# Chunked retention layer, gated MLP, and feed-forward keeping two of four activations

A Trainium2 kernel in raw Bass, and a series of changes to it. Each change is traced through the code, then its result is given.

Phase one takes 32 chunk steps of 128 rows through a retention layer with a running `state`; `tile2` then takes eight 512-token tiles through a gated MLP of 11 feature blocks, and `tile3` makes 16 turns, eight tiles for each half of the hidden units, in two sets of four blocks. Each operand of `mm3` is split into a high and a low F32R part, and `mm3` adds three products into PSUM. Weight pieces pass through the four slots of `stage`; the scalar engine writes the high part (`w_hi`) and the vector engine the low part (`w_lo`). In `tile3` the vector engine forms `hh`, `top_two` keeps two values of four by magnitude, and `add_down` adds the down products from banks 0 to 3 into `res`. The five engines run separate streams, ordered only by counting semaphores.

## The inputs

The reference program's inputs, by name, type and shape:

~~~text
L0_attn_hidden_states: float32 [4, 1024, 512]
L0_attn_attn_norm_w: float32 [512]
L0_attn_q_w: float32 [512, 512]
L0_attn_k_w: float32 [512, 512]
L0_attn_v_w: float32 [512, 1024]
L0_attn_g_w: float32 [512, 1024]
L0_attn_o_w: float32 [1024, 512]
L0_attn_gnorm_w: float32 [128]
L0_attn_mlp_norm_w: float32 [512]
L0_attn_gate_w: float32 [512, 2816]
L0_attn_down_w: float32 [1408, 512]
L0_ffn_w_gate: float32 [512, 2048]
L0_ffn_w_up: float32 [512, 2048]
L0_ffn_w_down: float32 [2048, 512]
~~~

## The kernel

This version passes the check below. Parts that the changes do not touch are left out, as marked.

~~~python
from contextlib import ExitStack
import concourse.bass as bass
from concourse import mybir
F32 = mybir.dt.float32
F32R = mybir.dt.float32r
BF16 = mybir.dt.bfloat16
ALU = mybir.AluOpType
ACT = mybir.ActivationFunctionType
AX_X = mybir.AxisListType.X
P = 128
B, L, D = 4, 1024, 512
H, DK, DV = 8, 64, 128
KC = D // P
CH = L // P
STEPS = B * CH
PAIRS = H // 2
INTER = 1408
FT = INTER // P
TOK = 512
SUB = TOK // P
TILES = B * L // TOK
HID = 2048
HALVES = 2
SETS = HID // HALVES // (4 * P)
LN_EPS, RMS_EPS = 1e-5, 1e-6
PIECE = 1024
NP1 = 16
NP2 = FT + (FT + 1) // 2
NP3 = 6 * SETS
KEPT = NP3
Q0, K0, V0, G0, O0 = 0, 2, 4, 8, 12
SLOTS = 4
COS, SIN, DEC, GAM, MASK, IDN, NCONST = 0, 512, 1024, 1040, 1552, 1680, 1808
def build_program(nc, x, attn_norm_w, q_w, k_w, v_w, g_w, o_w, gnorm_w, mlp_norm_w, gate_w, down_w,
# ... lines 35 to 38 left out
    x2_dram = nc.dram_tensor("x2_dram", (B * L, D), F32, kind="Internal").ap()
    y_dram = nc.dram_tensor("y_dram", (B * L, D), F32, kind="Internal").ap()
    z_dram = nc.dram_tensor("z_dram", (B * L, D), F32, kind="Internal").ap()
# ... lines 42 to 44 left out
    with ExitStack() as ctx:
        def sem(name):
            return ctx.enter_context(nc.semaphore(name))
        def sb(stack, name, shape, dt=F32):
            return stack.enter_context(nc.sbuf_tensor(name, shape, dt))
        ps = ctx.enter_context(nc.psum_tensor("ps", [P, 8, 512], F32))
        stage = sb(ctx, "stage", [P, SLOTS, PIECE])
        idn = sb(ctx, "idn", [P, P])
        norms = sb(ctx, "norms", [P, 2 * KC + 1])
        ssq = sb(ctx, "ssq", [P, SUB])
        sme = sb(ctx, "sme", [P, SUB])
        srs = sb(ctx, "srs", [P, SUB])
        st3 = sb(ctx, "st3", [P, SUB, 6])
        mv3 = sb(ctx, "mv3", [P, SUB, 2])
        ve3 = sb(ctx, "ve3", [P, SUB])
        rs3 = sb(ctx, "rs3", [P, SUB])
        pool_c = sb(ctx, "pool_c", [P, 3, 8])
        ident = idn[:]
        Wh = sb(ctx, "Wh", [P, KEPT, PIECE], F32R)
        Wl = sb(ctx, "Wl", [P, KEPT, PIECE], F32R)
        with ExitStack() as c1:
            tab = sb(c1, "tab", [P, IDN])
            hTh = sb(c1, "hTh", [P, KC, P], F32R)
            hTl = sb(c1, "hTl", [P, KC, P], F32R)
            xt = sb(c1, "xt", [P, D])
# ... lines 70 to 91 left out
            h = rs_flat[:, 0:D]
        x2t = sb(ctx, "x2t", [P, SUB, D])
        h2 = sb(ctx, "h2", [P, SUB, D])
        res = sb(ctx, "res", [P, SUB, D])
        h2Th = sb(ctx, "h2Th", [P, KC, TOK], F32R)
        h2Tl = sb(ctx, "h2Tl", [P, KC, TOK], F32R)
        sg2 = sb(ctx, "sg2", [P, 2, TOK])
        with ExitStack() as c2:
            W2h = sb(c2, "W2h", [P, 2 * (NP2 - KEPT) - FT % 2, PIECE // 2], F32R)
            W2l = sb(c2, "W2l", [P, 2 * (NP2 - KEPT) - FT % 2, PIECE // 2], F32R)
            u2 = sb(c2, "u2", [P, 2, TOK])
            u2h = sb(c2, "u2h", [P, 2, TOK], F32R)
            u2l = sb(c2, "u2l", [P, 2, TOK], F32R)
        with ExitStack() as c3:
            hh = sb(c3, "hh", [P, 4, TOK])
            ab = sb(c3, "ab", [P, 4, TOK])
            cmp = sb(c3, "cmp", [P, 6, TOK], BF16)
            win = sb(c3, "win", [P, 4, TOK], BF16)
            u3h = sb(c3, "u3h", [P, 4, TOK], F32R)
            u3l = sb(c3, "u3l", [P, 4, TOK], F32R)
        consts_in = sem("consts_in")
        pool_c_set = sem("pool_c_set")
        staged = [sem(f"staged{i}") for i in range(SLOTS)]
        w_hi = sem("w_hi")
        w_lo = sem("w_lo")
        x_in = sem("x_in")
        stat = sem("stat")
        mean_var = sem("mean_var")
        nrm_chain = sem("nrm_chain")
        rstd_ok = sem("rstd_ok")
# ... lines 122 to 197 left out
        def place(phase, at, lo, width):
            if at < KEPT:
                return Wh[:, at, lo:lo + width], Wl[:, at, lo:lo + width]
            two = (W1h, W1l) if phase == 1 else (W2h, W2l)
            if phase == 1:
                return tuple(w[:, at - KEPT, lo:lo + width] for w in two)
            half, lo = 2 * (at - KEPT) + lo // 512, lo % 512
            if width <= 512:
                return tuple(w[:, half, lo:lo + width] for w in two)
            return tuple(w[:, half:half + 2].rearrange("p a n -> p (a n)") for w in two)
        def rows2(w, j, cols=slice(None)):
            return w.rearrange("(a p) n -> p a n", p=P)[:, 2 * j:2 * j + 2, cols]
        def pieces():
# ... lines 211 to 238 left out
        PIECES = list(pieces())
        ENDS = [NP1, NP1 + NP2, NP1 + NP2 + NP3, NP1 + NP2 + 2 * NP3]
# ... lines 241 to 243 left out
        def need(eng, s, n):
            if not isinstance(n, int) or n > 0:
                eng.wait_ge(s, n)
        def load_pieces(eng, first, end):
            for n in range(first, end):
                need(eng, w_lo, n - SLOTS + 1)
                for col, src in PIECES[n][0]:
                    width = src.shape[1] * src.shape[2]
                    dst = stage[:, n % SLOTS, col:col + width].rearrange("p (a n) -> p a n", a=src.shape[1])
                    eng.dma_start(dst, src).then_inc(staged[n % SLOTS], 16)
        def split_pieces(eng, first, end, hi):
            for n in range(first, end):
                loads, parts, phase, at = PIECES[n]
                raw = stage[:, n % SLOTS]
                eng.wait_ge(staged[n % SLOTS], 16 * loads_before[n])
                if not hi:
                    eng.wait_ge(w_hi, n + 1)
                if parts == "group":
                    for a in range(2):
                        src = raw[:, 512 * a:512 * a + 512].rearrange("p (g r) -> p r g", r=4)
                        dh, dl = (w.rearrange("p (r g) -> p r g", r=4) for w in place(phase, at, 512 * a, 512))
                        if hi:
                            ins = eng.copy(dh, src)
                        else:
                            ins = eng.tensor_tensor(dl, src, dh.bitcast(F32), ALU.subtract)
                else:
                    for col, width, norm in parts:
                        scale = norms[:, norm:norm + 1] if norm is not None else 1.0
                        src = raw[:, col:col + width]
                        dh, dl = place(phase, at, col, width)
                        if phase == 2 and at < FT:
                            src = raw.rearrange("p (g n) -> p g n", g=2)[:, :, col:col + width]
                            dh, dl = (w.rearrange("p (g n) -> p g n", g=2)[:, :, col:col + width]
                                      for w in place(phase, at, 0, PIECE))
                        if hi:
                            ins = eng.activation(dh, src, ACT.Copy, scale=scale)
                        else:
                            ins = eng.scalar_tensor_tensor(out=dl, in0=src, scalar=scale, in1=dh.bitcast(F32),
                                                           op0=ALU.mult, op1=ALU.subtract)
                ins.then_inc(w_hi if hi else w_lo, 1)
        def mm3(pe, dst, lh, ll, rh, rl, start, stop):
            pe.matmul(dst, lh, rh, start=start, stop=False)
            pe.matmul(dst, lh, rl, start=False, stop=False)
            return pe.matmul(dst, ll, rh, start=False, stop=stop)
        def row_tile(t):
            return (t % B) * CH + t // B
        def due2(f):
            upto = lambda f: min(NP2, 3 * (f + 2) // 2 + 3)
            return NP1 + (upto(f - 1) if f else 4), NP1 + max(upto(f), 4)
        def h2T_banks(t):
            return (7, 4, 5, 6) if isinstance(t, int) and t == 0 else (6, 7, 4, 5)
        t1 = TILES
        NEW = range(ENDS[2], ENDS[3])
        SCHEDULE3 = [((0,), dict(first=True)), ((1, t1 - 1), {}),
                     ((t1 - 1,), dict(fresh=[None] * 4 + list(NEW[0:4]))),
                     ((t1,), dict(fresh=NEW[4:12])),
                     ((t1 + 1, 2 * t1 - 1), {}), ((2 * t1 - 1,), dict(last=True))]
        def run3(eng, tile, turns, how):
            if len(turns) == 1:
                tile(turns[0], **how)
            else:
                with eng.Fori(*turns) as t:
                    tile(t, **how)
        def tile_at(a, i):
            return a[bass.ds(i, 1)].rearrange("a p s d -> p (a s) d")
        block = ctx.enter_context(nc.Block())
        @block.sync
        def _(sp):
# ... lines 312 to 324 left out
            def row_at(a, t):
                return a[bass.ds(row_tile(t), 1)].rearrange("a p d -> p (a d)")
            def load_x(t):
                sp.wait_ge(x1_ok, t)
                sp.dma_start(xt[:], row_at(x_rows, t)).then_inc(x_in, 16)
            def store_x2(t):
                sp.wait_ge(x2_ok, t + 1)
                sp.dma_start(row_at(x2_rows, t), x2).then_inc(x2_out, 16)
            with sp.Fori(0, STEPS - 3) as t:
# ... lines 334 to 336 left out
            for t in range(STEPS - 3, STEPS - 1):
                sp.wait_ge(x2_ok, t + 1)
                sp.dma_start(x2_rows[row_tile(t)], x2).then_inc(x2_out, 16)
            sp.wait_ge(o_ps, STEPS)
            sp.dma_start(x2t[:], x2_tiles[0]).then_inc(x2t_in, 16)
            sp.dma_start(res[:], x_tiles[0]).then_inc(xres_in, 16)
            sp.wait_ge(x2_ok, STEPS)
            sp.dma_start(x2_rows[row_tile(STEPS - 1)], x2).then_inc(x2_out, 16)
            load_pieces(sp, NP1 + SLOTS, NP1 + 9)
            sp.wait_ge(res_ok, 1)
            sp.wait_ge(x2_out, 16 * STEPS)
            sp.dma_start(x2t[:], x2_tiles[1]).then_inc(x2t_in, 16)
            load_pieces(sp, NP1 + 9, ENDS[1])
# ... lines 350 to 371 left out
            def fetch_y(t):
                sp.wait_ge(xn_ok, SUB * t)
                sp.dma_start(x2t[:], y_tiles[t % TILES]).then_inc(yt_in, 16)
            def store_sum(t):
                src, dst = (y_tiles, z_tiles) if t < TILES else (z_tiles, out_tiles)
                sp.wait_ge(acc_ok, SUB * (t + 1))
                sp.dma_start(dst[t % TILES], res[:]).then_inc(acc_out, 16)
                sp.wait_ge(acc_out, 16 * (t + 1))
                if t < HALVES * TILES - 1:
                    src = y_tiles if t + 1 < TILES else z_tiles
                    sp.dma_start(res[:], src[(t + 1) % TILES]).then_inc(acc_in, 16)
# ... lines 383 to 403 left out
        def _(pool):
# ... lines 405 to 424 left out
            def head_scalars(t):
                pool.wait_ge(oss_ok, t + 1)
                pool.tensor_tensor(ome[:], oss[:], rms_eps, ALU.add).then_inc(ome_ok, 1)
                pool.wait_ge(ome_ok, t + 1)
                pool.tensor_tensor(ors[:], ome[:], minus_half, ALU.pow).then_inc(ors_ok, 1)
            norm_scalars(0)
            norm_scalars(1)
            head_scalars(0)
            with pool.Fori(1, STEPS - 1) as t:
                norm_scalars(t + 1)
                head_scalars(t)
            head_scalars(STEPS - 1)
            def rms_scalars(t):
                pool.wait_ge(ssq_ok, SUB * t + SUB)
                pool.tensor_tensor(sme[:], ssq[:], rms_eps[:, 0:SUB], ALU.add).then_inc(sme_ok, 1)
                pool.wait_ge(sme_ok, t + 1)
                pool.tensor_tensor(srs[:], sme[:], minus_half[:, 0:SUB], ALU.pow).then_inc(srs_ok, 1)
            def residual(t):
                pool.wait_ge(xres_in, 16 * t + 16)
                pool.wait_ge(x2t_in, 16 * t + 16)
                pool.wait_ge(h2_ok, SUB * t + SUB)
                pool.tensor_tensor(res[:], res[:], x2t[:], ALU.add).then_inc(res_ok, 1)
            rms_scalars(0)
            residual(0)
            with pool.Fori(1, TILES) as t:
                rms_scalars(t)
                residual(t)
            with pool.Fori(0, HALVES * TILES) as t:
                pool.wait_ge(mv3_ok, SUB * t + SUB)
                pool.tensor_tensor(ve3[:], mv3[:, :, 1], ln_eps[:, 0:SUB], ALU.add).then_inc(ve3_ok, 1)
                pool.wait_ge(ve3_ok, t + 1)
                pool.tensor_tensor(rs3[:], ve3[:], minus_half[:, 0:SUB], ALU.pow).then_inc(rs3_ok, 1)
        @block.scalar
        def _(act):
            def make_h(t):
                act.wait_ge(x1_ok, t + 1)
                act.wait_ge(rstd_ok, 2 * t + 2)
                slot = x1[:, t % 2] if isinstance(t, int) else x1[:, bass.ds(t % 2, 1)].rearrange("p a d -> p (a d)")
                act.activation(h, slot, ACT.Copy, scale=nrm[:, 5:6]).then_inc(h_ok, 1)
            def hT_round(t):
                act.wait_ge(hT_ps, t + 1)
                act.copy(hTh[:].rearrange("p k t -> p (k t)"), ps[:, 7]).then_inc(hT_hi, 1)
            def onT_round(t):
                for j in range(2):
                    act.wait_ge(onT_ps, 2 * t + j + 1)
                    act.copy(onTh[:, 4 * j:4 * j + 4].rearrange("p h t -> p (h t)"), ps[:, 4 + j]).then_inc(onT_hi, 1)
            def step(t, first, last):
# ... lines 472 to 475 left out
                if first:
                    split_pieces(act, 8, 11, True)
                act.wait_ge(v_ps, t + 1)
                act.copy(v[:].rearrange("p h e -> p (h e)"), ps[:, 2:4].rearrange("p a n -> p (a n)")).then_inc(v_ok, 1)
                if first:
                    split_pieces(act, 11, 12, True)
                act.wait_ge(qkT_ps, 2 * t + 1)
                qT = ps[:, 0].rearrange("p (r i) -> p r i", r=PAIRS)
# ... lines 484 to 493 left out
                if first:
                    split_pieces(act, 12, 14, True)
                act.wait_ge(g_ps, 2 * t + 2)
                act.activation(sg[:, 4:8].rearrange("p h e -> p (h e)"), ps[:, 5], ACT.Silu).then_inc(sg_ok, 1)
# ... lines 498 to 502 left out
            act.wait_ge(consts_in, 80)
            split_pieces(act, 0, 2, True)
            make_h(0)
            hT_round(0)
            split_pieces(act, 2, 8, True)
            step(0, True, False)
            split_pieces(act, 14, NP1, True)
            with act.Fori(1, STEPS - 1) as t:
                step(t, False, False)
            step(STEPS - 1, False, True)
            split_pieces(act, NP1, NP1 + 1, True)
            onT_round(STEPS - 1)
            def square_x2(t):
                act.wait_ge(x2t_in, 16 * t + 16)
                for s in range(SUB):
                    act.activation(h2[:, s], x2t[:, s], ACT.Square, scale=D ** -0.5,
                                   accum_out=ssq[:, s:s + 1]).then_inc(ssq_ok, 1)
            def make_h2(t):
                act.wait_ge(srs_ok, t + 1)
                for s in range(SUB):
                    act.activation(h2[:, s], x2t[:, s], ACT.Copy, scale=srs[:, s:s + 1]).then_inc(h2_ok, 1)
            def h2T_round(t):
                for k, bank in enumerate(h2T_banks(t)):
                    act.wait_ge(h2T_ps, KC * t + k + 1)
                    act.copy(h2Th[:, k], ps[:, bank]).then_inc(h2T_hi, 1)
            def tile2(t, first, last):
                for f in range(FT):
                    act.wait_ge(up2_ps, FT * t + f + 1)
                    act.activation(sg2[:, f % 2], ps[:, 4 + 2 * (f % 2)], ACT.Silu).then_inc(sg2_ok, 1)
                    act.wait_ge(u2_ok, FT * t + f + 1)
                    if f >= 2:
                        act.wait_ge(down2, FT * t + f - 1)
                    act.copy(u2h[:, f % 2], u2[:, f % 2]).then_inc(u2_hi, 1)
                    if first:
                        split_pieces(act, *due2(f), True)
                    if last and f:
                        split_pieces(act, ENDS[1] + f - 1, ENDS[1] + f, True)
                    if not last and f == 5:
                        square_x2(t + 1)
                    if not last and f == 6:
                        make_h2(t + 1)
                if not last:
                    h2T_round(t + 1)
                else:
                    split_pieces(act, ENDS[1] + FT - 1, ENDS[2] - 1, True)
                    h2T_round(TILES)
                    split_pieces(act, ENDS[2] - 1, ENDS[2], True)
            square_x2(0)
            make_h2(0)
            split_pieces(act, NP1 + 1, NP1 + 4, True)
            h2T_round(0)
            tile2(0, True, False)
# ... lines 555 to 557 left out
            def xnT_round(t):
                for k in range(KC):
                    act.wait_ge(h2T_ps, KC * (t + TILES) + k + 1)
                    act.copy(h2Th[:, k], ps[:, 4 + k]).then_inc(h2T_hi, 1)
            def tile3(t, first=False, last=False, fresh=()):
                for s in range(SETS):
                    n = SETS * t + s
                    for m in range(4):
                        act.wait_ge(up3_ps, 4 * n + m + 1)
                        act.activation(sg2[:, m % 2], ps[:, 4 + 2 * (m % 2)], ACT.Silu).then_inc(sg3_ok, 1)
                        act.wait_ge(hh_ok, 4 * n + m + 1)
                        act.activation(ab[:, m], hh[:, m], ACT.Abs).then_inc(ab_ok, 1)
                        if fresh and fresh[4 * s + m] is not None:
                            split_pieces(act, fresh[4 * s + m], fresh[4 * s + m] + 1, True)
                    if s == 1 and not last:
                        xnT_round(t + 1)
                    act.wait_ge(kept, 4 * n + 4)
                    if not (first and s == 0):
                        act.wait_ge(down3, n)
                    act.copy(u3h[:], hh[:]).then_inc(u3_hi, 1)
            for step3 in SCHEDULE3:
                run3(act, tile3, *step3)
        @block.vector
        def _(dve):
            def x1_slot(t):
                return x1[:, t % 2] if isinstance(t, int) else x1[:, bass.ds(t % 2, 1)].rearrange("p a d -> p (a d)")
            def stats(t):
                dve.wait_ge(x_in, 16 * t + 16)
                dve.bn_stats(st[:, 0:6], xt[:]).then_inc(stat, 1)
            def aggregate():
                dve.bn_aggr(mv[:], st[:, 0:6]).then_inc(mean_var, 1)
            def make_x1(t):
                dve.wait_ge(rstd_ok, 2 * t + 1)
                dve.tensor_scalar(x1_slot(t), xt[:], mv[:, 0:1], nrm[:, 1:2], ALU.subtract,
                                  ALU.mult).then_inc(x1_ok, 1)
            def hT_rest(t):
                dve.wait_ge(hT_hi, t + 1)
                dve.tensor_tensor(hTl[:].rearrange("p k t -> p (k t)"), ps[:, 7],
                                  hTh[:].rearrange("p k t -> p (k t)").bitcast(F32), ALU.subtract).then_inc(hT_lo, 1)
            def onT_rest(n):
                for j in range(2):
                    dve.wait_ge(onT_hi, n - 1 + j if isinstance(n, int) else n + (j - 1))
                    dve.tensor_tensor(onTl[:, 4 * j:4 * j + 4].rearrange("p h t -> p (h t)"), ps[:, 4 + j],
                                      onTh[:, 4 * j:4 * j + 4].rearrange("p h t -> p (h t)").bitcast(F32),
                                      ALU.subtract).then_inc(onT_lo, 1)
            def add_residual(t, made):
                dve.wait_ge(qk_ok, made + 1 if made < STEPS else made)
                dve.wait_ge(attn_ps, made)
                dve.tensor_tensor(x2, x1_slot(t), ps[:, 6], ALU.add).then_inc(x2_ok, 1)
            def step(t, first, last):
                prev = t - 1 if isinstance(t, int) else None
                c = t // B
                dve.wait_ge(qk_ps, t + 1)
# ... lines 611 to 663 left out
            def update_state(t):
                b = t % B
                sb_ = state[:, b] if isinstance(t, int) else state[:, bass.ds(b, 1)].rearrange("p a n -> p (a n)")
                dve.wait_ge(u_ps, t + 1)
                dve.tensor_tensor(sb_, sb_, ps[:, 6], ALU.add).then_inc(state_sum, 1)
                dve.wait_ge(state_sum, t + 1)
                dve.tensor_tensor(sb_, sb_, tab[:, GAM:GAM + PAIRS * DV], ALU.mult).then_inc(state_ok, 1)
            def add_residual_prev(t):
                slot = x1[:, bass.ds((t + 1) % 2, 1)].rearrange("p a d -> p (a d)")
                dve.wait_ge(qk_ok, t + 1)
                dve.wait_ge(attn_ps, t)
                dve.tensor_tensor(x2, slot, ps[:, 6], ALU.add).then_inc(x2_ok, 1)
            dve.memset(state[:], 0.0).then_inc(state_ok, 1)
            dve.wait_ge(consts_in, 80)
# ... lines 678 to 680 left out
            make_x1(0)
            split_pieces(dve, 0, 2, False)
            hT_rest(0)
            split_pieces(dve, 2, 8, False)
            dve.wait_ge(state_ok, 1)
            step(0, True, False)
            split_pieces(dve, 14, NP1, False)
            step(1, False, False)
            with dve.Fori(2, STEPS - 1) as t:
                step(t, False, False)
            step(STEPS - 1, False, True)
            split_pieces(dve, NP1, NP1 + 1, False)
            onT_rest(2 * STEPS)
            dve.wait_ge(x2_out, 16 * (STEPS - 1))
            add_residual(STEPS - 1, STEPS)
            def stats3(t):
                dve.wait_ge(yt_in, 16 * t + 16)
                for s in range(SUB):
                    dve.bn_stats(st3[:, s], x2t[:, s]).then_inc(st3_ok, 1)
                dve.wait_ge(st3_ok, SUB * t + SUB)
            def aggregate3():
                for s in range(SUB):
                    dve.bn_aggr(mv3[:, s], st3[:, s]).then_inc(mv3_ok, 1)
            def norm3(t, parts):
                dve.wait_ge(rs3_ok, t + 1)
                for s in parts:
                    dve.tensor_scalar(h2[:, s], x2t[:, s], mv3[:, s, 0:1], rs3[:, s:s + 1], ALU.subtract,
                                      ALU.mult).then_inc(xn_ok, 1)
            def h2T_rest(t):
                for k, bank in enumerate(h2T_banks(t)):
                    dve.wait_ge(h2T_hi, KC * t + k + 1)
                    dve.tensor_tensor(h2Tl[:, k], ps[:, bank], h2Th[:, k].bitcast(F32), ALU.subtract)\
                       .then_inc(h2T_lo, 1)
            def tile2(t, first, last):
                for f in range(FT):
                    dve.wait_ge(sg2_ok, FT * t + f + 1)
                    dve.tensor_tensor(u2[:, f % 2], ps[:, 5 + 2 * (f % 2)], sg2[:, f % 2], ALU.mult)\
                       .then_inc(u2_ok, 1)
                    dve.wait_ge(u2_hi, FT * t + f + 1)
                    dve.tensor_tensor(u2l[:, f % 2], u2[:, f % 2], u2h[:, f % 2].bitcast(F32), ALU.subtract)\
                       .then_inc(u2_lo, 1)
                    if first:
                        split_pieces(dve, *due2(f), False)
                    if last and f:
                        split_pieces(dve, ENDS[1] + f - 1, ENDS[1] + f, False)
                    if last and f == 5:
                        stats3(0)
                    if last and f == 6:
                        aggregate3()
                    if last and f == 7:
                        norm3(0, range(SUB))
                if not last:
                    h2T_rest(t + 1)
                else:
                    split_pieces(dve, ENDS[1] + FT - 1, ENDS[2] - 1, False)
                    h2T_rest(TILES)
                    split_pieces(dve, ENDS[2] - 1, ENDS[2], False)
                dve.wait_ge(down2, FT * t + FT)
                dve.wait_ge(res_ok, t + 1)
                for s in range(SUB):
                    dve.tensor_tensor(res[:, s], res[:, s], ps[:, s], ALU.add).then_inc(y_ok, 1)
            split_pieces(dve, NP1 + 1, NP1 + 4, False)
            h2T_rest(0)
            dve.wait_ge(x2_out, 16 * STEPS)
            tile2(0, True, False)
            with dve.Fori(1, TILES - 1) as t:
                tile2(t, False, False)
            tile2(TILES - 1, False, True)
            def xnT_rest(t):
                for k in range(KC):
                    dve.wait_ge(h2T_hi, KC * (t + TILES) + k + 1)
                    dve.tensor_tensor(h2Tl[:, k], ps[:, 4 + k], h2Th[:, k].bitcast(F32), ALU.subtract)\
                       .then_inc(h2T_lo, 1)
            def top_two(n):
                dve.wait_ge(ab_ok, 4 * n + 4)
                dve.tensor_tensor(cmp[:, 0:2], ab[:, 0:2], ab[:, 2:4], ALU.is_ge).then_inc(cmp_ok, 1)
                dve.tensor_tensor(cmp[:, 2], ab[:, 0], ab[:, 3], ALU.is_ge).then_inc(cmp_ok, 1)
                dve.tensor_tensor(cmp[:, 3], ab[:, 1], ab[:, 2], ALU.is_ge).then_inc(cmp_ok, 1)
                dve.tensor_tensor(cmp[:, 4], ab[:, 0], ab[:, 1], ALU.is_ge).then_inc(cmp_ok, 1)
                dve.tensor_tensor(cmp[:, 5], ab[:, 2], ab[:, 3], ALU.is_ge).then_inc(cmp_ok, 1)
                dve.wait_ge(cmp_ok, 5 * n + 5)
                dve.tensor_tensor(win[:, 0:2], cmp[:, 0:2], cmp[:, 2:4], ALU.add).then_inc(win_ok, 1)
                dve.tensor_tensor(win[:, 2], cmp[:, 0], cmp[:, 3], ALU.add).then_inc(win_ok, 1)
                dve.tensor_tensor(win[:, 3], cmp[:, 1], cmp[:, 2], ALU.add).then_inc(win_ok, 1)
                dve.wait_ge(win_ok, 3 * n + 3)
                for m, other, op in ((0, 4, ALU.add), (1, 4, ALU.subtract), (2, 5, ALU.subtract), (3, 5, ALU.add)):
                    dve.tensor_tensor(win[:, m], win[:, m], cmp[:, other], op).then_inc(win2_ok, 1)
                dve.wait_ge(win2_ok, 4 * n + 4)
                for m, op, bound in ((0, ALU.is_ge, 2.0), (1, ALU.is_ge, 1.0), (2, ALU.is_le, 0.0), (3, ALU.is_le, 1.0)):
                    dve.scalar_tensor_tensor(out=hh[:, m], in0=win[:, m], scalar=bound, in1=hh[:, m], op0=op,
                                             op1=ALU.mult).then_inc(kept, 1)
            def add_down(t, made):
                dve.wait_ge(down3, made)
                dve.wait_ge(acc_in, t)
                for s in range(SUB):
                    dve.tensor_tensor(res[:, s], res[:, s], ps[:, s], ALU.add).then_inc(acc_ok, 1)
            def tile3(t, first=False, last=False, fresh=()):
                for s in range(SETS):
                    n = SETS * t + s
                    need(dve, u3_lo, n)
                    for m in range(4):
                        dve.wait_ge(sg3_ok, 4 * n + m + 1)
                        dve.tensor_tensor(hh[:, m], ps[:, 5 + 2 * (m % 2)], sg2[:, m % 2], ALU.mult)\
                           .then_inc(hh_ok, 1)
                        if fresh and fresh[4 * s + m] is not None:
                            split_pieces(dve, fresh[4 * s + m], fresh[4 * s + m] + 1, False)
                        if s == 1 and m == 0 and not first:
                            add_down(16 * t, SETS * t)
                        if s == 1 and m in (1, 2) and not last:
                            norm3(t + 1, (2 * m - 2, 2 * m - 1))
                    if s == 1 and not last:
                        xnT_rest(t + 1)
                    top_two(n)
                    if s == 0 and not last:
                        stats3(t + 1)
                    dve.wait_ge(u3_hi, n + 1)
                    dve.tensor_tensor(u3l[:], hh[:], u3h[:].bitcast(F32), ALU.subtract).then_inc(u3_lo, 1)
                    if s == 0 and not last:
                        aggregate3()
            for step3 in SCHEDULE3:
                run3(dve, tile3, *step3)
            add_down(16 * HALVES * TILES, SETS * HALVES * TILES)
        @block.tensor
        def _(pe):
            def hT_turn(t):
                pe.wait_ge(h_ok, t + 1)
                for k in range(KC):
                    ins = pe.transpose(ps[:, 7, k * P:k * P + P], h[:, k * P:k * P + P], ident)
                ins.then_inc(hT_ps, 1)
            def project(bank, piece, wide, col, weights=False):
                for k in range(KC):
                    at = piece + (k // 2 if wide == 512 else k)
                    lo = (k % 2) * 512 if wide == 512 else col
                    if weights:
                        pe.wait_ge(w_lo, at + 1)
                    ins = mm3(pe, ps[:, bank], hTh[:, k], hTl[:, k], *place(1, at, lo, 512), k == 0, k == KC - 1)
                return ins
            def onT_turn():
                for j in range(H):
                    ins = pe.transpose(ps[:, 4 + j // 4, (j % 4) * P:(j % 4) * P + P], sc[:, j], ident)
                    if j % 4 == 3:
                        ins.then_inc(onT_ps, 1)
            def out_project():
                for j in range(H):
                    at, lo = O0 + j // 2, (j % 2) * 512
                    ins = mm3(pe, ps[:, 6], onTh[:, j], onTl[:, j], *place(1, at, lo, 512), j == 0, j == H - 1)
                ins.then_inc(attn_ps, 1)
            def step(t, first, last):
# ... lines 829 to 873 left out
                if not first:
                    pe.wait_ge(x2_ok, t)
                for j in range(H):
                    ins = pe.matmul(ps[64 * (j % 2):64 * (j % 2) + 64, 6, (j // 2) * DV:(j // 2) * DV + DV],
# ... lines 878 to 885 left out
            step(STEPS - 1, False, True)
            pe.wait_ge(on_ok, STEPS)
            onT_turn()
            pe.wait_ge(onT_lo, 2 * STEPS)
            pe.wait_ge(state_sum, STEPS - 1)
            out_project()
            def h2T_turn(k, bank):
                for s in range(SUB):
                    ins = pe.transpose(ps[:, bank, s * P:s * P + P], h2[:, s, k * P:k * P + P], ident)
                ins.then_inc(h2T_ps, 1)
            def up2(t, f, weights):
                if weights:
                    pe.wait_ge(w_lo, NP1 + f + f // 2 + 1)
                if f >= 2:
                    pe.wait_ge(u2_ok, FT * t + f - 1)
                for g in range(2):
                    for k in range(KC):
                        lo = 512 * g + P * k
                        ins = mm3(pe, ps[:, 4 + 2 * (f % 2) + g], *place(2, f, lo, P), h2Th[:, k], h2Tl[:, k],
                                  k == 0, k == KC - 1)
                ins.then_inc(up2_ps, 1)
            def down2_add(t, f, weights):
                if weights:
                    pe.wait_ge(w_lo, min(NP1 + 3 * (f // 2) + 3, ENDS[1]))
                pe.wait_ge(u2_lo, FT * t + f + 1)
                if f == 0 and (not isinstance(t, int) or t > 0):
                    pe.wait_ge(y_ok, SUB * t)
                for s in range(SUB):
                    ins = mm3(pe, ps[:, s], u2h[:, f % 2, s * P:s * P + P], u2l[:, f % 2, s * P:s * P + P],
                              *place(2, FT + f // 2, 512 * (f % 2), 512), f == 0, f == FT - 1)
                ins.then_inc(down2, 1)
            def tile2(t, first, last):
                pe.wait_ge(h2T_lo, KC * t + KC)
                for f in range(FT):
                    up2(t, f, first)
                    if f == FT - 1:
                        if last:
                            pe.wait_ge(xn_ok, SUB)
                        else:
                            pe.wait_ge(h2_ok, SUB * t + 2 * SUB)
                        pe.wait_ge(u2_ok, FT * t + FT - 1)
                        h2T_turn(0, 6)
                        h2T_turn(1, 7)
                    if f:
                        down2_add(t, f - 1, first)
                pe.wait_ge(u2_ok, FT * t + FT)
                h2T_turn(2, 4)
                h2T_turn(3, 5)
                down2_add(t, FT - 1, first)
            pe.wait_ge(h2_ok, SUB)
            for k, bank in enumerate(h2T_banks(0)):
                if bank == 6:
                    pe.wait_ge(x2_ok, STEPS)
                h2T_turn(k, bank)
            tile2(0, True, False)
            with pe.Fori(1, TILES - 1) as t:
                tile2(t, False, False)
            tile2(TILES - 1, False, True)
            def up3(t, s, m, weights):
                n = 4 * (SETS * t + s) + m
                if s or m >= 2:
                    pe.wait_ge(hh_ok, n - 1)
                for g in range(2):
                    for k in range(KC):
                        at, lo = 4 * s + 2 * g + k // 2, 512 * (k % 2) + P * m
                        if weights and m == 0:
                            pe.wait_ge(w_lo, weights + at + 1)
                        ins = mm3(pe, ps[:, 4 + 2 * (m % 2) + g], *place(3, at, lo, P), h2Th[:, k], h2Tl[:, k],
                                  k == 0, k == KC - 1)
                ins.then_inc(up3_ps, 1)
            def down3_add(s, members, done):
                for m in members:
                    for j in range(SUB):
                        ins = mm3(pe, ps[:, j], u3h[:, m, j * P:j * P + P], u3l[:, m, j * P:j * P + P],
                                  *place(3, 4 * SETS + 2 * s + m // 2, 512 * (m % 2), 512),
                                  s == 0 and m == 0, s == SETS - 1 and m == 3)
                if done:
                    ins.then_inc(down3, 1)
            def tile3(t, first=False, last=False, fresh=()):
                weights = ENDS[1] if first else ENDS[2] if isinstance(t, int) and t == TILES else 0
                pe.wait_ge(h2T_lo, KC * (t + TILES) + KC)
                for m in range(4):
                    up3(t, 0, m, weights)
                if not first:
                    pe.wait_ge(u3_lo, SETS * t)
                    down3_add(1, range(4), True)
                for m in range(4):
                    up3(t, 1, m, weights)
                if weights:
                    pe.wait_ge(w_lo, weights + NP3)
                if not last:
                    pe.wait_ge(xn_ok, SUB * t + 2 * SUB)
                    pe.wait_ge(hh_ok, 4 * SETS * t + 4 * SETS - 1)
                    h2T_turn(0, 4)
                    h2T_turn(1, 5)
                pe.wait_ge(u3_lo, SETS * t + 1)
                if first:
                    pe.wait_ge(y_ok, SUB * TILES)
                else:
                    pe.wait_ge(acc_ok, SUB * t)
                down3_add(0, range(0, 2), False)
                if not last:
                    pe.wait_ge(hh_ok, 4 * SETS * t + 4 * SETS)
                    h2T_turn(2, 6)
                    h2T_turn(3, 7)
                down3_add(0, range(2, 4), True)
            for step3 in SCHEDULE3:
                run3(pe, tile3, *step3)
            pe.wait_ge(u3_lo, SETS * HALVES * TILES)
            down3_add(1, range(4), True)
_INS = ["hidden_states", "attn_norm_w", "q_w", "k_w", "v_w", "g_w", "o_w", "gnorm_w", "mlp_norm_w",
        "gate_w", "down_w"]
_FFN = ["w_gate", "w_up", "w_down"]
def _constants():
    import numpy as np
    f = np.float32
    inv = (f(1.0) / np.power(f(10000.0), np.arange(0, DK, 2, dtype=f) / f(DK))).astype(f)
    ang = (np.arange(L, dtype=f)[:, None] * inv).astype(f).astype(np.float64)
    cos, sin = np.cos(ang), np.sin(ang)
    by_chunk = lambda a: a.reshape(CH, P, DK).transpose(1, 0, 2).reshape(P, CH * DK)
# ... lines 1006 to 1018 left out
def kernel(**inputs):
# ... lines 1020 to 1029 left out
    for name, a in arrays.items():
        args.append(nc.dram_tensor(name, a.shape, _mybir.dt.from_np(a.dtype), kind="ExternalInput").ap())
    out = nc.dram_tensor("out_0", (B, L, D), _mybir.dt.float32, kind="ExternalOutput").ap()
# ... lines 1033 to 1036 left out
~~~

## The check

Each version is built for the chip and then run in the instruction-level simulator with its race detector on. The run must end, and the outputs must be finite and agree with the reference within bounds. A version can fail by a data race (a PSUM bank conflict among them), a semaphore race, a deadlock, NaN or inf, wrong values, a read of memory that it has not written, or a refusal by the build. The simulator fills memory that was never written with NaN and refuses most reads of bytes that still belong to an earlier tile.

## Change 1, to the kernel above

~~~diff
--- before.py
+++ after.py
@@ -978,7 +978,6 @@
                     pe.wait_ge(hh_ok, 4 * SETS * t + 4 * SETS - 1)
                     h2T_turn(0, 4)
                     h2T_turn(1, 5)
-                pe.wait_ge(u3_lo, SETS * t + 1)
                 if first:
                     pe.wait_ge(y_ok, SUB * TILES)
                 else:
~~~

The change removes the tensor engine's wait on `u3_lo` that stood before the set-0 `down3_add` calls in `tile3`. Two things are to be checked: whether the remaining waits on `hh_ok`, `y_ok` and `acc_ok` place the set-0 writes of `u3h` and `u3l` before `down3_add(0, range(0, 2))` reads them, and whether that order also holds in the last tile, which skips the `if not last` waits.

In tile `t` the vector engine issues the write of `u3l` late in set 0; it waits for `u3_hi` (the copy into `u3h`) and raises `u3_lo` to 2t+1. Set 1 has n = 2t+1 and opens with `need(dve, u3_lo, n)`, so its products, which lift `hh_ok` past 8t+4, start only after both buffers are complete. The tensor engine runs all of `up3(t, 1, m)` before the set-0 `down3_add`; at m = 3, `pe.wait_ge(hh_ok, n - 1)` has n = 8t+7 and asks for 8t+6. By the end of set 0 the count is only 8t+4, so this wait already implies `u3_lo` at 2t+1. The argument does not need `y_ok` or `acc_ok`, which guard banks 0 to 3.

The last tile skips the `hh_ok` waits under `if not last`, but the wait in `up3` depends on `if s or m >= 2`, which holds for every m in set 1. At t = 15 it asks for 126 while set 0 ends at 124, and increments 125 and 126 follow the vector engine's wait for `u3_lo` at 31. At t = 0, `need` sees n = 1 and emits its wait as well.

Verdict: it passes the check.

Result: the version passed the check.

## Change 2, to the kernel above

~~~diff
--- before.py
+++ after.py
@@ -295,8 +295,8 @@
         t1 = TILES
         NEW = range(ENDS[2], ENDS[3])
         SCHEDULE3 = [((0,), dict(first=True)), ((1, t1 - 1), {}),
-                     ((t1 - 1,), dict(fresh=[None] * 4 + list(NEW[0:4]))),
-                     ((t1,), dict(fresh=NEW[4:12])),
+                     ((t1 - 1,), dict(fresh=[(), (), (), ()] + list(NEW[0:4]))),
+                     ((t1,), dict(fresh=list(NEW[4:8]) + [(), (), (), ()] + list(NEW[8:12]))),
                      ((t1 + 1, 2 * t1 - 1), {}), ((2 * t1 - 1,), dict(last=True))]
         def run3(eng, tile, turns, how):
             if len(turns) == 1:
@@ -449,6 +449,7 @@
             with pool.Fori(1, TILES) as t:
                 rms_scalars(t)
                 residual(t)
+            pool.wait_ge(down2, FT * TILES - 1)
             with pool.Fori(0, HALVES * TILES) as t:
                 pool.wait_ge(mv3_ok, SUB * t + SUB)
                 pool.tensor_tensor(ve3[:], mv3[:, :, 1], ln_eps[:, 0:SUB], ALU.add).then_inc(ve3_ok, 1)
@@ -522,7 +523,7 @@
                 for s in range(SUB):
                     act.activation(h2[:, s], x2t[:, s], ACT.Copy, scale=srs[:, s:s + 1]).then_inc(h2_ok, 1)
             def h2T_round(t):
-                for k, bank in enumerate(h2T_banks(t)):
+                for k, bank in enumerate((4, 5, 6, 7) if isinstance(t, int) and t == TILES else (6, 7, 4, 5)):
                     act.wait_ge(h2T_ps, KC * t + k + 1)
                     act.copy(h2Th[:, k], ps[:, bank]).then_inc(h2T_hi, 1)
             def tile2(t, first, last):
@@ -567,14 +568,17 @@
                         act.activation(sg2[:, m % 2], ps[:, 4 + 2 * (m % 2)], ACT.Silu).then_inc(sg3_ok, 1)
                         act.wait_ge(hh_ok, 4 * n + m + 1)
                         act.activation(ab[:, m], hh[:, m], ACT.Abs).then_inc(ab_ok, 1)
-                        if fresh and fresh[4 * s + m] is not None:
-                            split_pieces(act, fresh[4 * s + m], fresh[4 * s + m] + 1, True)
+                        for piece in (p for p in fresh[4 * s + m:4 * s + m + 1] if p != ()):
+                            split_pieces(act, piece, piece + 1, True)
                     if s == 1 and not last:
                         xnT_round(t + 1)
                     act.wait_ge(kept, 4 * n + 4)
                     if not (first and s == 0):
                         act.wait_ge(down3, n)
                     act.copy(u3h[:], hh[:]).then_inc(u3_hi, 1)
+                    if s == 0:
+                        for piece in fresh[4 * SETS:]:
+                            split_pieces(act, piece, piece + 1, True)
             for step3 in SCHEDULE3:
                 run3(act, tile3, *step3)
         @block.vector
@@ -698,12 +702,11 @@
                 for s in range(SUB):
                     dve.bn_stats(st3[:, s], x2t[:, s]).then_inc(st3_ok, 1)
                 dve.wait_ge(st3_ok, SUB * t + SUB)
-            def aggregate3():
+            def norm3(t):
                 for s in range(SUB):
                     dve.bn_aggr(mv3[:, s], st3[:, s]).then_inc(mv3_ok, 1)
-            def norm3(t, parts):
                 dve.wait_ge(rs3_ok, t + 1)
-                for s in parts:
+                for s in range(SUB):
                     dve.tensor_scalar(h2[:, s], x2t[:, s], mv3[:, s, 0:1], rs3[:, s:s + 1], ALU.subtract,
                                       ALU.mult).then_inc(xn_ok, 1)
             def h2T_rest(t):
@@ -726,9 +729,7 @@
                     if last and f == 5:
                         stats3(0)
                     if last and f == 6:
-                        aggregate3()
-                    if last and f == 7:
-                        norm3(0, range(SUB))
+                        norm3(0)
                 if not last:
                     h2T_rest(t + 1)
                 else:
@@ -782,21 +783,22 @@
                         dve.wait_ge(sg3_ok, 4 * n + m + 1)
                         dve.tensor_tensor(hh[:, m], ps[:, 5 + 2 * (m % 2)], sg2[:, m % 2], ALU.mult)\
                            .then_inc(hh_ok, 1)
-                        if fresh and fresh[4 * s + m] is not None:
-                            split_pieces(dve, fresh[4 * s + m], fresh[4 * s + m] + 1, False)
-                        if s == 1 and m == 0 and not first:
-                            add_down(16 * t, SETS * t)
-                        if s == 1 and m in (1, 2) and not last:
-                            norm3(t + 1, (2 * m - 2, 2 * m - 1))
+                        for piece in (p for p in fresh[4 * s + m:4 * s + m + 1] if p != ()):
+                            split_pieces(dve, piece, piece + 1, False)
                     if s == 1 and not last:
                         xnT_rest(t + 1)
                     top_two(n)
+                    if s == 0 and not first:
+                        add_down(16 * t, SETS * t)
                     if s == 0 and not last:
                         stats3(t + 1)
                     dve.wait_ge(u3_hi, n + 1)
                     dve.tensor_tensor(u3l[:], hh[:], u3h[:].bitcast(F32), ALU.subtract).then_inc(u3_lo, 1)
                     if s == 0 and not last:
-                        aggregate3()
+                        norm3(t + 1)
+                    if s == 0:
+                        for piece in fresh[4 * SETS:]:
+                            split_pieces(dve, piece, piece + 1, False)
             for step3 in SCHEDULE3:
                 run3(dve, tile3, *step3)
             add_down(16 * HALVES * TILES, SETS * HALVES * TILES)
~~~

The change reschedules `fresh` pieces and `add_down`, merges `aggregate3` into `norm3`, adds a pool wait on `down2`, and replaces the bank order in `h2T_round`. Two things are to be checked: whether pool's wait on `down2` is met without work that the vector engine issues only after `norm3(0)`, and whether `h2T_round` reads each `ps` bank that `h2T_turn` fills and `h2T_rest` reads for the same `k`.

`FT * TILES - 1` is 87, and the 87th `down2` comes from `down2_add(7, 9)`, which waits for `u2_lo` at 87. At f = 6 of `tile2(7)` the vector engine has brought `u2_lo` to 84 and enters `norm3(0)`, which waits for `rs3_ok`; pool raises `rs3_ok` only behind its wait on `down2`. That circle is closed, but it lies in the last `tile2`.

Earlier, `h2T_round(0)` on the scalar engine takes (6, 7, 4, 5), since t is not `TILES`. The tensor engine and `h2T_rest` still use `h2T_banks(0)`, (7, 4, 5, 6). At k = 0, `h2T_ps` at 1 reports bank 7 filled, while the copy reads bank 6. Bank 6 holds the sums that `add_residual(STEPS - 1, STEPS)` reads on the vector engine.

`pe.wait_ge(x2_ok, STEPS)` stands only before k = 3, so `h2T_ps` at 1 does not cover that read. `x2t_in` and `srs_ok` do not follow it either, and sync's loads after its own such wait begin at piece 20, past the pieces split here. The Trainium skill's PSUM page counts two unordered reads of one bank and quadrant as a collision.

Verdict: it fails with a data race.

Result: the version failed with a data race.

~~~text
PsumBankConflict: PSUM bank conflict (core 0): Activation READ(ps) and the earlier DVE READ(ps) both use PSUM bank 6, partitions 0-31, and nothing orders them: the earlier instruction is DVE instruction #599 and engine Activation is only synchronized with DVE instructions through #598. Two engines may not access one 2048-byte PSUM bank within the same 32-partition quadrant at the same time, reads included and whether or not their bytes overlap (here partitions 0-127 on DVE and 0-127 on Activation): the bank is one single-ported RAM per partition and the hardware does not arbitrate. On trn2 the NEFF runs to completion and NRT reports TRAINIUM_NC_ERROR_TYPE_PSUM_COLLISION (NRT_EXEC_COMPLETED_WITH_ERR, code 1004), a colliding read can return corrupted data and a colliding Activation or DVE write is mostly dropped; measured for every pairing of a PE write, an Activation read or write and a DVE read or write in one block, clean across quadrants and across banks. Order the two with a semaphore wait, or put them on different banks. (neuron-cc's scheduler fences such pairs, in a pass concourse does not run; Tile serializes the accesses to each PSUM bank.)
[cut]
~~~

## Change 3, to the kernel above

~~~diff
--- before.py
+++ after.py
@@ -791,6 +791,8 @@
                     if s == 1 and not last:
                         xnT_rest(t + 1)
                     top_two(n)
+                    if s == 0 and not first:
+                        add_down(16 * t, SETS * t)
                     if s == 0 and not last:
                         stats3(t + 1)
                     dve.wait_ge(u3_hi, n + 1)
~~~

The change adds a call of `add_down(16 * t, SETS * t)` after `top_two` in set 0 of every `tile3` except the first, and keeps the call in set 1. Two things are to be checked: whether each tile's sums in `ps` are added into `res` exactly once, and whether the counts of `acc_ok` match the thresholds on which `store_sum` and the tensor engine wait.

At t = 1 both calls are `add_down(16, 2)`: each waits for `down3` at 2 and `acc_in` at 16, adds `ps[:, 0]` to `ps[:, 3]` into `res`, and increments `acc_ok` four times. Between the calls the banks do not change, because `up3(1, 1, 3)` waits for `hh_ok` at 14 and the vector engine issues that product after the second call. The second call therefore adds tile 0's sums again.

The first call brings `acc_ok` to 4, the threshold of sync's store of tile 0. Sync stores `res`, waits for `acc_out` at 16 and starts a load of `res`, which overwrites it with tile 1's rows. The call at t = 2 asks for `acc_in` at 32, so this load is the one that lifts the count from 16 to 32.

The second call at t = 1 asks only for 16, which was met before the first. No wait between the calls names `acc_in`, so it reads and writes `res` while that load may still be landing. `acc_ok` also stands at 8 then, which meets sync's wait for its store of tile 1 before tile 1's sums are added.

Verdict: it fails with a data race.

Result: the version failed with a data race.

~~~text
RaceCondition: Single-core race (core 0)
READ(res) without proper synchronization with prior op WRITE(res) that updates acc_in to 32, but this READ only waited on acc_in >= 16. The prior op is SDMA packets on HWDGE queue of SP (qSPDynamicHW) engines 0,1,2,3,4,5,6,7,8,9,10,11,12,13,14,15 (#154 on engine 0).
Prior Instruction I-291 :  SP DMACopy out=[dt.float32@res_set:[[2048, 128], [512, 4], [1, 512]], R64[SP_bcreg0_lo:SP_bcreg0_hi]] in=[dt.float32@y_dram_set:R[SP_tmp_289][[512, 128], [65536, 4], [1, 512]], R64[SP_bcreg0_lo:SP_bcreg0_hi]] queue=qSPDynamicHW mode=Copy oob_is_err=True cce_op=AluOpType.bypass single_packet=False ant_dge_precooked=True  update:S[acc_in]+=16
[cut]
~~~
